# Startup reworked: split table loads, low weight halves on GpSimd, a separate start schedule on the tensor engine, shorter lag, last layer-1 pair in native fp32

A Trainium2 kernel in raw Bass, reviewed for correctness before it was run.

## The reference

~~~python
import numpy as np
import jax
import jax.numpy as jnp
def _softmax(x, axis=-1):
    return jax.nn.softmax(x, axis=axis)
def _gelu(x):
    return jax.nn.gelu(x, approximate=True)
def _silu(x):
    return jax.nn.silu(x)
def _sigmoid(x):
    return jax.nn.sigmoid(x)
def _layernorm(x, axis=-1, eps=1e-05):
    m = jnp.mean(x, axis=axis, keepdims=True)
    v = jnp.var(x, axis=axis, keepdims=True)
    return (x - m) / jnp.sqrt(v + eps)
def _scatter_add(tgt, idx, src, axis=0):
    return tgt.at[idx].add(src)
def _segment_sum(src, seg, n):
    return jax.ops.segment_sum(src, seg, n)
kernel_name = 'mk_rec_standalone_d1_rec_r8_242de6'
def setup_inputs(seed: int=0):
    np.random.seed(seed)
    _w = jnp.asarray
    def _rec_inputs():
        import jax
        import jax.numpy as jnp
        _rk = jax.random.key(seed)
        r_x = -0.000718957 + 1.00057 * jax.random.normal(jax.random.fold_in(_rk, 1), (512, 40, 32), jnp.float32)
        return r_x
    r_x = _rec_inputs()
    def _L0_rec_setup():
        import jax, jax.numpy as jnp
        import numpy as np
        B, F0, D = (256, 40, 32)
        LAYER0, LAYER1 = (128, 128)
        key = jax.random.key(seed)
        k1, k2, k3 = jax.random.split(key, 3)
        x = jax.random.normal(k1, (B, F0, D), dtype=jnp.float32)
        W0 = jax.random.normal(k2, (F0, F0, LAYER0), dtype=jnp.float32) * 0.05
        b0 = jnp.zeros((LAYER0,), dtype=jnp.float32)
        W1 = jax.random.normal(k3, (F0, LAYER0 // 2, LAYER1), dtype=jnp.float32) * 0.05
        b1 = jnp.zeros((LAYER1,), dtype=jnp.float32)
        return {'x': x, 'W0': W0, 'b0': b0, 'W1': W1, 'b1': b1}
    _L0_rec_all = _L0_rec_setup()
    _L0_rec_in = {k: v for k, v in _L0_rec_all.items() if k in ('W0', 'b0', 'W1', 'b1')}
    del _L0_rec_all
    return {'r_x': r_x, 'L0_rec_W0': _L0_rec_in['W0'], 'L0_rec_b0': _L0_rec_in['b0'], 'L0_rec_W1': _L0_rec_in['W1'], 'L0_rec_b1': _L0_rec_in['b1']}
def reference(r_x, L0_rec_W0, L0_rec_b0, L0_rec_W1, L0_rec_b1):
    import jax
    import jax.numpy as jnp
    def _L0_rec_ref(x, W0, b0, W1, b1):
        import jax, jax.numpy as jnp
        import numpy as np
        B, F0, D = (256, 40, 32)
        LAYER0, LAYER1 = (128, 128)
        h0 = jax.nn.relu(jnp.einsum('bid,bjd,ijs->bsd', x, x, W0) + b0[None, :, None])
        half = LAYER0 // 2
        next_hidden, direct0 = (h0[:, :half, :], h0[:, half:, :])
        direct1 = jax.nn.relu(jnp.einsum('bid,bjd,ijs->bsd', x, next_hidden, W1) + b1[None, :, None])
        result = jnp.concatenate([direct0, direct1], axis=1)
        return jnp.sum(result, axis=-1)
    y = _L0_rec_ref(r_x, L0_rec_W0, L0_rec_b0, L0_rec_W1, L0_rec_b1)
    return y
_drawn_inputs = setup_inputs
def setup_inputs(seed=0):
    import zlib
    import numpy as np
    out = dict(_drawn_inputs(seed))
    spreads = {'L0_rec_b0': (0.0, 0.312), 'L0_rec_b1': (0.0, 0.1)}
    factors = {}
    for name, (base, spread) in spreads.items():
        noise = np.random.default_rng([zlib.crc32(name.encode()), seed]).standard_normal(out[name].shape)
        drawn = base * np.exp(spread * noise) if base else spread * noise
        out[name] = jnp.asarray(drawn.astype(out[name].dtype))
    for name, factor in factors.items():
        out[name] = (out[name] * factor).astype(out[name].dtype)
    return out
~~~

## The kernel before

This version passed the check below.

~~~python
from contextlib import ExitStack
import numpy as np
import concourse.bass as bass
from concourse import mybir
B, F, D = 512, 40, 32
S0, S1 = 128, 128
HALF = S0 // 2
N = B * D
NC = 512
CHUNKS = N // NC
BC = NC // D
XR = 2 * F
ROT = 128 // F
K0 = ROT * F
T0 = (F // 2 + 1) // ROT
K1 = 128
T1 = F * HALF // K1
T = T0 + T1
POOL, DVE, NATIVE = "pool", "dve", "native"
LAG = 6
RING = 3
BC_SLOTS, PROD_SLOTS, HI_SLOTS, LO_SLOTS = 3, 6, 14, 7
def _0(i, mode=DVE):
    return (0, tuple(t for t in (2 * i, 2 * i + 1) if t < T0), mode, 2 if i < 2 else 1)
def _1(i, mode=POOL):
    return (1, (2 * i, 2 * i + 1), mode, 0)
FULL = [_0(2), _1(0), _1(1), _0(3), _1(2), _1(3), _1(4), _1(5), _0(0), _1(6), _1(7), _0(1), _1(8), _1(9)]
PLACES = len(FULL)
def only(ahead, modes={}):
    return [p[:2] + (modes.get(p[3], p[2]), p[3]) if p[3] in ahead else None for p in FULL]
PHASES = {
    "pre": only((2,), {2: NATIVE}),
    "first": only((1, 2), {1: NATIVE}),
    "full": FULL,
    "late": only((0, 1)),
    "last": only((0,)),
}
PHASE_OF = {-2: "pre", -1: "first", CHUNKS - 2: "late", CHUNKS - 1: "last"}
WAYS = (POOL, DVE, NATIVE)
def phase_of(c):
    return PHASE_OF.get(c, "full") if isinstance(c, int) else "full"
def counted(phase, k, ways):
    return sum(p is not None and p[2] in ways for p in PHASES[phase][:k])
def done(c, k=PLACES, ways=WAYS):
    if isinstance(c, int):
        return sum(counted(phase_of(b), PLACES, ways) for b in range(-2, c)) + counted(phase_of(c), k, ways)
    before = counted("pre", PLACES, ways) + counted("first", PLACES, ways) + counted("full", k, ways)
    return counted("full", PLACES, ways) * c + before
def slot(u, k, slots):
    return ((1 + u) % RING * PLACES + k) % slots
def last_user(c, k, slots, ways):
    while True:
        k -= slots
        if k < 0:
            c, k = c - 1, k + PLACES
        if isinstance(c, int) and c < -2:
            return None
        pair = PHASES[phase_of(c)][k]
        if pair is not None and pair[2] in ways:
            return c, k, pair[2]
def rows_of(layer):
    return K1 if layer else K0
def sel_tables():
    sel = np.zeros((XR, T, 128), np.float32)
    for half in range(2):
        for t in range(T0):
            for p in range(K0):
                sel[2 * ((p // ROT + ROT * t + p % ROT) % F) + half, t, p] = 1
        for t in range(T1):
            for p in range(K1):
                sel[2 * (2 * t + p // HALF) + half, T0 + t, p] = 1
    p = np.arange(128)
    flags = np.stack([p % 2 == 1, p % ROT > 0, p % ROT < ROT - 1], 1).astype(np.float32)
    return sel, flags
def build(nc, xT, w0_ij, w0_ji, w1, b0, b1, sel_dram, flags_dram, yT):
    f32, f32r = mybir.dt.float32, mybir.dt.float32r
    ALU, ACT = mybir.AluOpType, mybir.ActivationFunctionType
    AX = mybir.AxisListType.X
    with ExitStack() as ctx:
        def sb(name, shape, dt=f32):
            return ctx.enter_context(nc.sbuf_tensor(name, shape, dt))
        def ps(name, shape):
            return ctx.enter_context(nc.psum_tensor(name, shape, f32))
        def sem(name):
            return ctx.enter_context(nc.semaphore(name))
        w = sb("w", [128, T, S0])
        w_hi = sb("w_hi", [128, T, S0], f32r)
        w_lo = sb("w_lo", [128, T, S0], f32r)
        sel = sb("sel", [XR, T, 128], f32r)
        flags = sb("flags", [128, 3])
        bias0 = sb("bias0", [128, 1])
        bias0h = sb("bias0h", [128, 1])
        bias1 = sb("bias1", [128, 1])
        x_rows = sb("x_rows", [XR, RING, NC])
        x_cut = sb("x_cut", [XR, NC], f32r)
        x_half = sb("x_half", [XR, RING, NC], f32r)
        x_left = sb("x_left", [128, RING, NC])
        h = sb("h", [128, RING, NC])
        direct0 = sb("direct0", [128, RING, NC])
        direct1 = sb("direct1", [128, RING, NC])
        prod = sb("prod", [128, PROD_SLOTS, 2, NC])
        prod_hi = sb("prod_hi", [128, HI_SLOTS, 2, NC], f32r)
        prod_lo = sb("prod_lo", [128, LO_SLOTS, 2, NC], f32r)
        y0 = sb("y0", [128, B])
        y1 = sb("y1", [128, B])
        flat = prod[:].rearrange("p s e n -> p (s e n)")
        sel_in = flat[:XR, :T * 128].rearrange("p (t s) -> p t s", s=128)
        w0_back = flat[:, T * 128:(T + T0) * 128].rearrange("p (t s) -> p t s", s=S0)
        bc = ps("bc", [128, BC_SLOTS, 2, NC])
        acc0 = ps("acc0", [128, NC])
        acc1 = ps("acc1", [128, NC])
        sel_loaded, w0_loaded, w1_loaded, bias_loaded = sem("sel_loaded"), sem("w0_loaded"), sem("w1_loaded"), sem("bias_loaded")
        x_rows_loaded = [sem(f"x_rows_loaded{i}") for i in range(RING)]
        x_left_loaded = [sem(f"x_left_loaded{i}") for i in range(RING)]
        sel_ready = sem("sel_ready")
        w0_summed, w0_hi_ready, w0_ready = sem("w0_summed"), sem("w0_hi_ready"), sem("w0_ready")
        w1_hi_ready, w1_ready = sem("w1_hi_ready"), sem("w1_ready")
        x_cut_ready = sem("x_cut_ready")
        x_half_ready = sem("x_half_ready")
        bc_ready = sem("bc_ready")
        prod_ready = sem("prod_ready")
        hi_ready = sem("hi_ready")
        pool_lo_ready = sem("pool_lo_ready")
        dve_lo_ready = sem("dve_lo_ready")
        pair_done = sem("pair_done")
        h_ready = sem("h_ready")
        direct0_ready = sem("direct0_ready")
        direct1_ready = sem("direct1_ready")
        y_ready = sem("y_ready")
        y_stored = sem("y_stored")
        block = ctx.enter_context(nc.Block())
        def turns(engine, turn):
            turn(-2, -3, 0)
            turn(-1, -2, 0)
            turn(0, -1, 0)
            loops = (CHUNKS - 3) // RING
            with engine.Fori(0, loops) as it:
                for u in range(RING):
                    turn(it * RING + (1 + u), u, it)
            for c in range(1 + RING * loops, CHUNKS):
                turn(c, (c - 1) % RING, (c - 1) // RING)
        def ring(u, ahead=0):
            return (1 + u + ahead) % RING
        def filling(u, it, ahead):
            return it + ((1 + u + ahead) // RING + 1)
        def has_layer0(c):
            return not isinstance(c, int) or -1 <= c < CHUNKS - 1
        def has_before(c):
            return not isinstance(c, int) or c >= 1
        def makes_x(c):
            return not isinstance(c, int) or -1 <= c < CHUNKS - 3
        def wait_halves_free(engine, c, k, slots):
            user = last_user(c, k, slots, (POOL, DVE))
            if user is not None:
                engine.wait_ge(pair_done, done(user[0], user[1] + 1))
        @block.sync
        def _(sp):
            def load_chunk(c, i):
                x_of = xT[:, bass.ds(c * NC, NC)].unsqueeze(1)
                sp.dma_start(x_rows[:, i, :], x_of.broadcast_to([F, 2, NC])).then_inc(x_rows_loaded[i], 16)
                sp.dma_start(x_left[:K0, i, :], x_of.broadcast_to([F, ROT, NC])).then_inc(x_left_loaded[i], 16)
            sp.dma_start(sel_in, sel_dram).then_inc(sel_loaded, 16)
            for c in range(RING):
                load_chunk(c, c)
            def refill(c, i):
                sp.wait_ge(x_half_ready, c - (RING - 1))
                sp.wait_ge(prod_ready, done(c - (RING + 1)))
                load_chunk(c, i)
            loops = (CHUNKS - RING - 1) // RING
            refill(RING, 0)
            with sp.Fori(0, loops) as it:
                for u in range(RING):
                    refill(it * RING + (RING + 1 + u), (1 + u) % RING)
            for c in range(RING + 1 + RING * loops, CHUNKS):
                refill(c, c % RING)
            sp.wait_ge(y_ready, 1)
            sp.dma_start(yT[:HALF, :], y0[HALF:, :]).then_inc(y_stored, 16)
            sp.dma_start(yT[HALF:, :], y1[:]).then_inc(y_stored, 16)
            sp.wait_ge(y_stored, 32)
        @block.gpsimd
        def _(pool):
            def halve(c, i):
                pool.wait_ge(x_cut_ready, c + 1)
                nc.gpsimd.tensor_tensor(x_half[:, i, :], x_rows[:, i, :], x_cut[:].bitcast(f32),
                                        ALU.subtract).then_inc(x_half_ready, 1)
            halve(0, 0)
            halve(1, 1)
            def turn(c, u, it):
                for k, pair in enumerate(PHASES[phase_of(c)]):
                    if pair is not None and pair[2] == POOL:
                        p, hi, lo = slot(u, k, PROD_SLOTS), slot(u, k, HI_SLOTS), slot(u, k, LO_SLOTS)
                        pool.wait_ge(hi_ready, done(c, k + 1, (POOL, DVE)))
                        wait_halves_free(pool, c, k, LO_SLOTS)
                        nc.gpsimd.tensor_tensor(prod_lo[:, lo], prod[:, p], prod_hi[:, hi].bitcast(f32),
                                                ALU.subtract).then_inc(pool_lo_ready, 1)
                    if k == X_AT and makes_x(c):
                        if has_before(c) or c == 0:
                            pool.wait_ge(bc_ready, done(c))
                        halve(c + 3, ring(u, 3))
            turns(pool, turn)
        @block.scalar
        def _(act):
            act.dma_start(w[:K0, :T0, :], w0_ij).then_inc(w0_loaded, 16)
            act.dma_start(w0_back[:K0], w0_ji).then_inc(w0_loaded, 16)
            act.dma_start(flags[:], flags_dram).then_inc(bias_loaded, 16)
            act.dma_start(bias0[:], b0).then_inc(bias_loaded, 16)
            act.dma_start(bias0h[:HALF], b0[:HALF]).then_inc(bias_loaded, 16)
            act.dma_start(bias0h[HALF:], b0[:HALF]).then_inc(bias_loaded, 16)
            act.dma_start(bias1[:], b1).then_inc(bias_loaded, 16)
            act.dma_start(w[:, T0:, :], w1).then_inc(w1_loaded, 16)
            def cut(c, i, times):
                act.wait_ge(x_rows_loaded[i], times * 16)
                if not isinstance(c, int) or c > 0:
                    act.wait_ge(x_half_ready, c)
                nc.scalar.activation(x_cut[:], x_rows[:, i, :], ACT.Copy, scale=flags[:XR, 0:1]).then_inc(x_cut_ready, 1)
            act.wait_ge(bias_loaded, 80)
            cut(0, 0, 1)
            act.wait_ge(sel_loaded, 16)
            nc.scalar.copy(sel[:], sel_in).then_inc(sel_ready, 1)
            act.wait_ge(w0_summed, 1)
            nc.scalar.copy(w_hi[:K0, :T0, :], w[:K0, :T0, :]).then_inc(w0_hi_ready, 1)
            cut(1, 1, 1)
            def read_acc0(c, i, pairs):
                act.wait_ge(pair_done, pairs)
                nc.scalar.activation(h[:HALF, i, :], acc0[:HALF, :], ACT.Relu, bias=bias0h[:HALF])
                nc.scalar.activation(h[HALF:, i, :], acc0[:HALF, :], ACT.Relu, bias=bias0h[HALF:]).then_inc(h_ready, 1)
                nc.scalar.activation(direct0[HALF:, i, :], acc0[HALF:, :], ACT.Relu, bias=bias0[HALF:]).then_inc(direct0_ready, 1)
            def read_acc1(c, i):
                act.wait_ge(pair_done, done(c))
                nc.scalar.activation(direct1[:, i, :], acc1[:], ACT.Relu, bias=bias1[:]).then_inc(direct1_ready, 1)
            def turn(c, u, it):
                for k, pair in enumerate(PHASES[phase_of(c)]):
                    if pair is not None and pair[2] != NATIVE:
                        layer, tiles, mode, ahead = pair
                        rows, nt, hi = rows_of(layer), len(tiles), slot(u, k, HI_SLOTS)
                        act.wait_ge(prod_ready, done(c, k + 1))
                        wait_halves_free(act, c, k, HI_SLOTS)
                        of = bc[:rows, slot(u, k, BC_SLOTS), :nt, :] if mode == DVE else prod[:rows, slot(u, k, PROD_SLOTS), :nt, :]
                        nc.scalar.copy(prod_hi[:rows, hi, :nt, :], of).then_inc(hi_ready, 1)
                    if k == ACC1_AT and has_before(c):
                        read_acc1(c - 1, ring(u, -1))
                    if k == ACC0_AT and has_layer0(c):
                        read_acc0(c + 1, ring(u, 1), done(c, LAYER0_END))
                    if k == X_AT and makes_x(c):
                        cut(c + 3, ring(u, 3), filling(u, it, 3))
                if isinstance(c, int) and c == -1:
                    act.wait_ge(w1_loaded, 16)
                    nc.scalar.copy(w_hi[:, T0:, :], w[:, T0:, :]).then_inc(w1_hi_ready, 1)
                if isinstance(c, int) and c == CHUNKS - 1:
                    read_acc1(c, ring(u))
            turns(act, turn)
        @block.vector
        def _(dve):
            dve.wait_ge(w0_loaded, 32)
            dve.wait_ge(bias_loaded, 80)
            for t, flag in ((0, 1), (T0 - 1, 2)):
                nc.vector.scalar_tensor_tensor(w[:K0, t, :], w0_back[:K0, t, :], flags[:K0, flag:flag + 1],
                                               w[:K0, t, :], ALU.mult, ALU.add)
            nc.vector.tensor_tensor(w[:K0, 1:T0 - 1, :], w[:K0, 1:T0 - 1, :], w0_back[:K0, 1:T0 - 1, :],
                                    ALU.add).then_inc(w0_summed, 1)
            dve.wait_ge(w0_hi_ready, 1)
            nc.vector.tensor_tensor(w_lo[:K0, :T0, :], w[:K0, :T0, :], w_hi[:K0, :T0, :].bitcast(f32),
                                    ALU.subtract).then_inc(w0_ready, 1)
            def reduce0(c, i):
                dve.wait_ge(direct0_ready, c + 1)
                nc.vector.tensor_reduce(y0[HALF:, bass.ds(c * BC, BC)],
                                        direct0[HALF:, i, :].rearrange("p (b d) -> p b d", d=D), AX, ALU.add)
            def reduce1(c, i):
                dve.wait_ge(direct1_ready, c + 1)
                return nc.vector.tensor_reduce(y1[:, bass.ds(c * BC, BC)],
                                               direct1[:, i, :].rearrange("p (b d) -> p b d", d=D), AX, ALU.add)
            def low(c, u, k, tiles):
                nt, hi, lo = len(tiles), slot(u, k, HI_SLOTS), slot(u, k, LO_SLOTS)
                dve.wait_ge(hi_ready, done(c, k + 1, (POOL, DVE)))
                wait_halves_free(dve, c, k, LO_SLOTS)
                nc.vector.tensor_tensor(prod_lo[:K0, lo, :nt, :], bc[:K0, slot(u, k, BC_SLOTS), :nt, :],
                                        prod_hi[:K0, hi, :nt, :].bitcast(f32), ALU.subtract).then_inc(dve_lo_ready, 1)
            def turn(c, u, it):
                places = PHASES[phase_of(c)]
                owed = None
                for k, pair in enumerate(places):
                    if pair is not None:
                        layer, tiles, mode, ahead = pair
                        rows, nt, i = rows_of(layer), len(tiles), ring(u, ahead)
                        b, p = slot(u, k, BC_SLOTS), slot(u, k, PROD_SLOTS)
                        dve.wait_ge(bc_ready, done(c, k + 1))
                        if layer == 0 and tiles[0] == 0:
                            dve.wait_ge(x_left_loaded[i], filling(u, it, ahead) * 16)
                        if layer == 1 and tiles[0] == 0:
                            dve.wait_ge(h_ready, c + 1)
                        if mode != DVE:
                            user = last_user(c, k, PROD_SLOTS, (POOL, NATIVE))
                            if user is not None and user[2] == POOL:
                                dve.wait_ge(pool_lo_ready, done(user[0], user[1] + 1, (POOL,)))
                            elif user is not None:
                                dve.wait_ge(pair_done, done(user[0], user[1] + 1))
                        fixed = (h if layer else x_left)[:rows, i, :].unsqueeze(1).broadcast_to([rows, nt, NC])
                        to = bc[:rows, b, :nt, :] if mode == DVE else prod[:rows, p, :nt, :]
                        nc.vector.tensor_tensor(to, bc[:rows, b, :nt, :], fixed, ALU.mult).then_inc(prod_ready, 1)
                        if mode == DVE:
                            owed = k
                    if owed is not None and (owed < k or k + 1 == PLACES or places[k + 1] is None):
                        low(c, u, owed, places[owed][1])
                        owed = None
                    if k == REDUCE0_AT and has_layer0(c):
                        reduce0(c + 1, ring(u, 1))
                    if k == REDUCE1_AT and has_before(c):
                        reduce1(c - 1, ring(u, -1))
                if isinstance(c, int) and c == -1:
                    dve.wait_ge(w1_hi_ready, 1)
                    nc.vector.tensor_tensor(w_lo[:, T0:, :], w[:, T0:, :], w_hi[:, T0:, :].bitcast(f32),
                                            ALU.subtract).then_inc(w1_ready, 1)
                if isinstance(c, int) and c == CHUNKS - 1:
                    reduce1(c, ring(u)).then_inc(y_ready, 1)
            turns(dve, turn)
        @block.tensor
        def _(pe):
            def broadcast(c, u, k):
                pair = PHASES[phase_of(c)][k]
                if pair is None:
                    return
                layer, tiles, mode, ahead = pair
                i, b = ring(u, ahead), slot(u, k, BC_SLOTS)
                if layer == 0 and tiles[0] == 0:
                    pe.wait_ge(x_half_ready, c + ahead + 1)
                user = last_user(c, k, BC_SLOTS, WAYS)
                if user is not None and user[2] == DVE:
                    pe.wait_ge(dve_lo_ready, done(user[0], user[1] + 1, (DVE,)))
                elif user is not None:
                    pe.wait_ge(prod_ready, done(user[0], user[1] + 1))
                for e, t in enumerate(tiles):
                    last = nc.tensor.matmul(bc[:rows_of(layer), b, e, :], sel[:, layer * T0 + t, :rows_of(layer)],
                                            x_half[:, i, :], start=True, stop=True)
                last.then_inc(bc_ready, 1)
            def contract(c, u, k):
                pair = PHASES[phase_of(c)][k]
                if pair is None:
                    return
                layer, tiles, mode, ahead = pair
                rows, acc = rows_of(layer), acc1 if layer else acc0
                p, hi, lo = slot(u, k, PROD_SLOTS), slot(u, k, HI_SLOTS), slot(u, k, LO_SLOTS)
                first, final = tiles[0] == 0, tiles[-1] == (T1 if layer else T0) - 1
                if first and layer == 0:
                    if isinstance(c, int) and c == -2:
                        pe.wait_ge(w0_ready, 1)
                    else:
                        pe.wait_ge(direct0_ready, c + ahead)
                if first and layer == 1:
                    if isinstance(c, int) and c == 0:
                        pe.wait_ge(w1_ready, 1)
                    else:
                        pe.wait_ge(direct1_ready, c)
                if mode == NATIVE:
                    pe.wait_ge(prod_ready, done(c, k + 1))
                    for e, t in enumerate(tiles):
                        last = nc.tensor.matmul(acc[:], w[:rows, layer * T0 + t, :], prod[:rows, p, e, :],
                                                start=(first and e == 0), stop=(final and e == len(tiles) - 1))
                else:
                    pe.wait_ge(hi_ready, done(c, k + 1, (POOL, DVE)))
                    for e, t in enumerate(tiles):
                        nc.tensor.matmul(acc[:], w_hi[:rows, layer * T0 + t, :], prod_hi[:rows, hi, e, :],
                                         start=(first and e == 0), stop=False)
                        nc.tensor.matmul(acc[:], w_lo[:rows, layer * T0 + t, :], prod_hi[:rows, hi, e, :],
                                         start=False, stop=False)
                    lo_ready = pool_lo_ready if mode == POOL else dve_lo_ready
                    pe.wait_ge(lo_ready, done(c, k + 1, (mode,)))
                    for e, t in enumerate(tiles):
                        last = nc.tensor.matmul(acc[:], w_hi[:rows, layer * T0 + t, :], prod_lo[:rows, lo, e, :],
                                                start=False, stop=(final and e == len(tiles) - 1))
                last.then_inc(pair_done, 1)
            pe.wait_ge(sel_ready, 1)
            def turn(c, u, it):
                if isinstance(c, int) and c == -2:
                    for k in range(LAG):
                        broadcast(c, u, k)
                for k in range(PLACES):
                    if k + LAG < PLACES:
                        broadcast(c, u, k + LAG)
                    elif not isinstance(c, int) or c < CHUNKS - 1:
                        broadcast(c + 1, u + 1, k + LAG - PLACES)
                    contract(c, u, k)
            turns(pe, turn)
LAYER0_END = 1 + next(k for k, p in enumerate(FULL) if p[0] == 0 and p[1][-1] == T0 - 1)
ACC1_AT = 4
ACC0_AT = 8
REDUCE1_AT = 6
REDUCE0_AT = 10
X_AT = 11
def kernel(r_x, L0_rec_W0, L0_rec_b0, L0_rec_W1, L0_rec_b1):
    import concourse.bacc as bacc
    from concourse.bass_utils import run_bass_kernel_spmd
    f32 = mybir.dt.float32
    x, w0, w1 = np.asarray(r_x), np.asarray(L0_rec_W0), np.asarray(L0_rec_W1)
    p, q = np.ogrid[:K0, :T0]
    i = p // ROT + 0 * q
    j = (i + ROT * q + p % ROT) % F
    sel, flags = sel_tables()
    arrays = {
        "x_dram": np.ascontiguousarray(x.transpose(1, 0, 2).reshape(F, N)),
        "w0_ij_dram": np.ascontiguousarray(w0[i, j]),
        "w0_ji_dram": np.ascontiguousarray(w0[j, i]),
        "w1_dram": np.ascontiguousarray(w1.reshape(T1, K1, S1).transpose(1, 0, 2)),
        "b0_dram": np.asarray(L0_rec_b0).reshape(S0, 1),
        "b1_dram": np.asarray(L0_rec_b1).reshape(S1, 1),
        "sel_dram": sel,
        "flags_dram": flags,
    }
    nc = bacc.Bacc("TRN2", target_bir_lowering=False, num_devices=1)
    d = {k: nc.dram_tensor(k, v.shape, f32, kind="ExternalInput").ap() for k, v in arrays.items()}
    y = nc.dram_tensor("y_dram", (S0 - HALF + S1, B), f32, kind="ExternalOutput").ap()
    build(nc, d["x_dram"], d["w0_ij_dram"], d["w0_ji_dram"], d["w1_dram"], d["b0_dram"],
          d["b1_dram"], d["sel_dram"], d["flags_dram"], y)
    r = run_bass_kernel_spmd(nc, [arrays], core_ids=[0])
    return np.ascontiguousarray(r.results[0]["y_dram"].T)
~~~

## The change

The change aims to shorten the time before the steady loop and to lighten the steady loop itself. Flags and biases come in one small DMA. The selection table is loaded and rounded in a layer-0 part and a layer-1 part, so the first broadcasts need only the first part, and both `w_lo` subtractions move to GpSimd. TensorE runs the two short opening turns from one list with its own `START_LAG`, then keeps a lag of five. The last layer-1 pair is contracted as plain fp32 from `prod`, which saves an ACT copy, a Pool subtraction and several matmuls per chunk.

~~~diff
--- before.py
+++ after.py
@@ -16,16 +16,17 @@
 K1 = 128
 T1 = F * HALF // K1
 T = T0 + T1
 POOL, DVE, NATIVE = "pool", "dve", "native"
-LAG = 6
+LAG = 5
+START_LAG = 3
 RING = 3
 BC_SLOTS, PROD_SLOTS, HI_SLOTS, LO_SLOTS = 3, 6, 14, 7
 def _0(i, mode=DVE):
     return (0, tuple(t for t in (2 * i, 2 * i + 1) if t < T0), mode, 2 if i < 2 else 1)
 def _1(i, mode=POOL):
     return (1, (2 * i, 2 * i + 1), mode, 0)
-FULL = [_0(2), _1(0), _1(1), _0(3), _1(2), _1(3), _1(4), _1(5), _0(0), _1(6), _1(7), _0(1), _1(8), _1(9)]
+FULL = [_0(2), _1(0), _1(1), _0(3), _1(2), _1(3), _1(4), _1(5), _0(0), _1(6), _1(7), _0(1), _1(8), _1(9, NATIVE)]
 PLACES = len(FULL)
 def only(ahead, modes={}):
     return [p[:2] + (modes.get(p[3], p[2]), p[3]) if p[3] in ahead else None for p in FULL]
 PHASES = {
@@ -71,9 +72,9 @@
                 sel[2 * (2 * t + p // HALF) + half, T0 + t, p] = 1
     p = np.arange(128)
     flags = np.stack([p % 2 == 1, p % ROT > 0, p % ROT < ROT - 1], 1).astype(np.float32)
     return sel, flags
-def build(nc, xT, w0_ij, w0_ji, w1, b0, b1, sel_dram, flags_dram, yT):
+def build(nc, xT, w0_ij, w0_ji, w1, sel_dram, columns_dram, yT):
     f32, f32r = mybir.dt.float32, mybir.dt.float32r
     ALU, ACT = mybir.AluOpType, mybir.ActivationFunctionType
     AX = mybir.AxisListType.X
     with ExitStack() as ctx:
@@ -86,12 +87,11 @@
         w = sb("w", [128, T, S0])
         w_hi = sb("w_hi", [128, T, S0], f32r)
         w_lo = sb("w_lo", [128, T, S0], f32r)
         sel = sb("sel", [XR, T, 128], f32r)
-        flags = sb("flags", [128, 3])
-        bias0 = sb("bias0", [128, 1])
-        bias0h = sb("bias0h", [128, 1])
-        bias1 = sb("bias1", [128, 1])
+        columns = sb("columns", [128, 6])
+        is_low, rotated, short = (columns[:, i:i + 1] for i in range(3))
+        bias0, bias0h, bias1 = (columns[:, i:i + 1] for i in range(3, 6))
         x_rows = sb("x_rows", [XR, RING, NC])
         x_cut = sb("x_cut", [XR, NC], f32r)
         x_half = sb("x_half", [XR, RING, NC], f32r)
         x_left = sb("x_left", [128, RING, NC])
@@ -108,14 +108,16 @@
         w0_back = flat[:, T * 128:(T + T0) * 128].rearrange("p (t s) -> p t s", s=S0)
         bc = ps("bc", [128, BC_SLOTS, 2, NC])
         acc0 = ps("acc0", [128, NC])
         acc1 = ps("acc1", [128, NC])
-        sel_loaded, w0_loaded, w1_loaded, bias_loaded = sem("sel_loaded"), sem("w0_loaded"), sem("w1_loaded"), sem("bias_loaded")
+        columns_loaded, sel0_loaded, sel1_loaded = sem("columns_loaded"), sem("sel0_loaded"), sem("sel1_loaded")
+        w0_loaded, w1_loaded = sem("w0_loaded"), sem("w1_loaded")
         x_rows_loaded = [sem(f"x_rows_loaded{i}") for i in range(RING)]
         x_left_loaded = [sem(f"x_left_loaded{i}") for i in range(RING)]
         sel_ready = sem("sel_ready")
-        w0_summed, w0_hi_ready, w0_ready = sem("w0_summed"), sem("w0_hi_ready"), sem("w0_ready")
-        w1_hi_ready, w1_ready = sem("w1_hi_ready"), sem("w1_ready")
+        w0_summed = sem("w0_summed")
+        w_hi_ready = sem("w_hi_ready")
+        w_lo_ready = sem("w_lo_ready")
         x_cut_ready = sem("x_cut_ready")
         x_half_ready = sem("x_half_ready")
         bc_ready = sem("bc_ready")
         prod_ready = sem("prod_ready")
@@ -158,11 +160,14 @@
             def load_chunk(c, i):
                 x_of = xT[:, bass.ds(c * NC, NC)].unsqueeze(1)
                 sp.dma_start(x_rows[:, i, :], x_of.broadcast_to([F, 2, NC])).then_inc(x_rows_loaded[i], 16)
                 sp.dma_start(x_left[:K0, i, :], x_of.broadcast_to([F, ROT, NC])).then_inc(x_left_loaded[i], 16)
-            sp.dma_start(sel_in, sel_dram).then_inc(sel_loaded, 16)
-            for c in range(RING):
-                load_chunk(c, c)
+            sp.dma_start(columns[:], columns_dram).then_inc(columns_loaded, 16)
+            load_chunk(0, 0)
+            sp.dma_start(sel_in[:, :T0, :], sel_dram[:, :T0, :]).then_inc(sel0_loaded, 16)
+            load_chunk(1, 1)
+            sp.dma_start(sel_in[:, T0:, :], sel_dram[:, T0:, :]).then_inc(sel1_loaded, 16)
+            load_chunk(2, 2)
             def refill(c, i):
                 sp.wait_ge(x_half_ready, c - (RING - 1))
                 sp.wait_ge(prod_ready, done(c - (RING + 1)))
                 load_chunk(c, i)
@@ -183,9 +188,15 @@
                 pool.wait_ge(x_cut_ready, c + 1)
                 nc.gpsimd.tensor_tensor(x_half[:, i, :], x_rows[:, i, :], x_cut[:].bitcast(f32),
                                         ALU.subtract).then_inc(x_half_ready, 1)
             halve(0, 0)
+            pool.wait_ge(w_hi_ready, 1)
+            nc.gpsimd.tensor_tensor(w_lo[:K0, :T0, :], w[:K0, :T0, :], w_hi[:K0, :T0, :].bitcast(f32),
+                                    ALU.subtract).then_inc(w_lo_ready, 1)
             halve(1, 1)
+            pool.wait_ge(w_hi_ready, 2)
+            nc.gpsimd.tensor_tensor(w_lo[:, T0:, :], w[:, T0:, :], w_hi[:, T0:, :].bitcast(f32),
+                                    ALU.subtract).then_inc(w_lo_ready, 1)
             def turn(c, u, it):
                 for k, pair in enumerate(PHASES[phase_of(c)]):
                     if pair is not None and pair[2] == POOL:
                         p, hi, lo = slot(u, k, PROD_SLOTS), slot(u, k, HI_SLOTS), slot(u, k, LO_SLOTS)
@@ -201,34 +212,33 @@
         @block.scalar
         def _(act):
             act.dma_start(w[:K0, :T0, :], w0_ij).then_inc(w0_loaded, 16)
             act.dma_start(w0_back[:K0], w0_ji).then_inc(w0_loaded, 16)
-            act.dma_start(flags[:], flags_dram).then_inc(bias_loaded, 16)
-            act.dma_start(bias0[:], b0).then_inc(bias_loaded, 16)
-            act.dma_start(bias0h[:HALF], b0[:HALF]).then_inc(bias_loaded, 16)
-            act.dma_start(bias0h[HALF:], b0[:HALF]).then_inc(bias_loaded, 16)
-            act.dma_start(bias1[:], b1).then_inc(bias_loaded, 16)
             act.dma_start(w[:, T0:, :], w1).then_inc(w1_loaded, 16)
             def cut(c, i, times):
                 act.wait_ge(x_rows_loaded[i], times * 16)
                 if not isinstance(c, int) or c > 0:
                     act.wait_ge(x_half_ready, c)
-                nc.scalar.activation(x_cut[:], x_rows[:, i, :], ACT.Copy, scale=flags[:XR, 0:1]).then_inc(x_cut_ready, 1)
-            act.wait_ge(bias_loaded, 80)
+                nc.scalar.activation(x_cut[:], x_rows[:, i, :], ACT.Copy, scale=is_low[:XR]).then_inc(x_cut_ready, 1)
+            act.wait_ge(columns_loaded, 16)
             cut(0, 0, 1)
-            act.wait_ge(sel_loaded, 16)
-            nc.scalar.copy(sel[:], sel_in).then_inc(sel_ready, 1)
+            act.wait_ge(sel0_loaded, 16)
+            nc.scalar.copy(sel[:, :T0, :], sel_in[:, :T0, :]).then_inc(sel_ready, 1)
             act.wait_ge(w0_summed, 1)
-            nc.scalar.copy(w_hi[:K0, :T0, :], w[:K0, :T0, :]).then_inc(w0_hi_ready, 1)
+            nc.scalar.copy(w_hi[:K0, :T0, :], w[:K0, :T0, :]).then_inc(w_hi_ready, 1)
             cut(1, 1, 1)
+            act.wait_ge(sel1_loaded, 16)
+            nc.scalar.copy(sel[:, T0:, :], sel_in[:, T0:, :]).then_inc(sel_ready, 1)
+            act.wait_ge(w1_loaded, 16)
+            nc.scalar.copy(w_hi[:, T0:, :], w[:, T0:, :]).then_inc(w_hi_ready, 1)
             def read_acc0(c, i, pairs):
                 act.wait_ge(pair_done, pairs)
                 nc.scalar.activation(h[:HALF, i, :], acc0[:HALF, :], ACT.Relu, bias=bias0h[:HALF])
                 nc.scalar.activation(h[HALF:, i, :], acc0[:HALF, :], ACT.Relu, bias=bias0h[HALF:]).then_inc(h_ready, 1)
                 nc.scalar.activation(direct0[HALF:, i, :], acc0[HALF:, :], ACT.Relu, bias=bias0[HALF:]).then_inc(direct0_ready, 1)
             def read_acc1(c, i):
                 act.wait_ge(pair_done, done(c))
-                nc.scalar.activation(direct1[:, i, :], acc1[:], ACT.Relu, bias=bias1[:]).then_inc(direct1_ready, 1)
+                nc.scalar.activation(direct1[:, i, :], acc1[:], ACT.Relu, bias=bias1).then_inc(direct1_ready, 1)
             def turn(c, u, it):
                 for k, pair in enumerate(PHASES[phase_of(c)]):
                     if pair is not None and pair[2] != NATIVE:
                         layer, tiles, mode, ahead = pair
@@ -242,26 +252,20 @@
                     if k == ACC0_AT and has_layer0(c):
                         read_acc0(c + 1, ring(u, 1), done(c, LAYER0_END))
                     if k == X_AT and makes_x(c):
                         cut(c + 3, ring(u, 3), filling(u, it, 3))
-                if isinstance(c, int) and c == -1:
-                    act.wait_ge(w1_loaded, 16)
-                    nc.scalar.copy(w_hi[:, T0:, :], w[:, T0:, :]).then_inc(w1_hi_ready, 1)
                 if isinstance(c, int) and c == CHUNKS - 1:
                     read_acc1(c, ring(u))
             turns(act, turn)
         @block.vector
         def _(dve):
             dve.wait_ge(w0_loaded, 32)
-            dve.wait_ge(bias_loaded, 80)
-            for t, flag in ((0, 1), (T0 - 1, 2)):
-                nc.vector.scalar_tensor_tensor(w[:K0, t, :], w0_back[:K0, t, :], flags[:K0, flag:flag + 1],
+            dve.wait_ge(columns_loaded, 16)
+            for t, flag in ((0, rotated), (T0 - 1, short)):
+                nc.vector.scalar_tensor_tensor(w[:K0, t, :], w0_back[:K0, t, :], flag[:K0],
                                                w[:K0, t, :], ALU.mult, ALU.add)
             nc.vector.tensor_tensor(w[:K0, 1:T0 - 1, :], w[:K0, 1:T0 - 1, :], w0_back[:K0, 1:T0 - 1, :],
                                     ALU.add).then_inc(w0_summed, 1)
-            dve.wait_ge(w0_hi_ready, 1)
-            nc.vector.tensor_tensor(w_lo[:K0, :T0, :], w[:K0, :T0, :], w_hi[:K0, :T0, :].bitcast(f32),
-                                    ALU.subtract).then_inc(w0_ready, 1)
             def reduce0(c, i):
                 dve.wait_ge(direct0_ready, c + 1)
                 nc.vector.tensor_reduce(y0[HALF:, bass.ds(c * BC, BC)],
                                         direct0[HALF:, i, :].rearrange("p (b d) -> p b d", d=D), AX, ALU.add)
@@ -305,12 +309,8 @@
                     if k == REDUCE0_AT and has_layer0(c):
                         reduce0(c + 1, ring(u, 1))
                     if k == REDUCE1_AT and has_before(c):
                         reduce1(c - 1, ring(u, -1))
-                if isinstance(c, int) and c == -1:
-                    dve.wait_ge(w1_hi_ready, 1)
-                    nc.vector.tensor_tensor(w_lo[:, T0:, :], w[:, T0:, :], w_hi[:, T0:, :].bitcast(f32),
-                                            ALU.subtract).then_inc(w1_ready, 1)
                 if isinstance(c, int) and c == CHUNKS - 1:
                     reduce1(c, ring(u)).then_inc(y_ready, 1)
             turns(dve, turn)
         @block.tensor
@@ -322,8 +322,10 @@
                 layer, tiles, mode, ahead = pair
                 i, b = ring(u, ahead), slot(u, k, BC_SLOTS)
                 if layer == 0 and tiles[0] == 0:
                     pe.wait_ge(x_half_ready, c + ahead + 1)
+                if isinstance(c, int) and c == 0 and layer == 1 and tiles[0] == 0:
+                    pe.wait_ge(sel_ready, 2)
                 user = last_user(c, k, BC_SLOTS, WAYS)
                 if user is not None and user[2] == DVE:
                     pe.wait_ge(dve_lo_ready, done(user[0], user[1] + 1, (DVE,)))
                 elif user is not None:
@@ -341,14 +343,16 @@
                 p, hi, lo = slot(u, k, PROD_SLOTS), slot(u, k, HI_SLOTS), slot(u, k, LO_SLOTS)
                 first, final = tiles[0] == 0, tiles[-1] == (T1 if layer else T0) - 1
                 if first and layer == 0:
                     if isinstance(c, int) and c == -2:
-                        pe.wait_ge(w0_ready, 1)
+                        pe.wait_ge(w0_summed, 1)
                     else:
                         pe.wait_ge(direct0_ready, c + ahead)
+                    if isinstance(c, int) and c == -1:
+                        pe.wait_ge(w_lo_ready, 1)
                 if first and layer == 1:
                     if isinstance(c, int) and c == 0:
-                        pe.wait_ge(w1_ready, 1)
+                        pe.wait_ge(w_lo_ready, 2)
                     else:
                         pe.wait_ge(direct1_ready, c)
                 if mode == NATIVE:
                     pe.wait_ge(prod_ready, done(c, k + 1))
@@ -370,16 +374,27 @@
                 last.then_inc(pair_done, 1)
             pe.wait_ge(sel_ready, 1)
             def turn(c, u, it):
                 if isinstance(c, int) and c == -2:
-                    for k in range(LAG):
-                        broadcast(c, u, k)
+                    start()
+                    return
+                if isinstance(c, int) and c == -1:
+                    return
                 for k in range(PLACES):
                     if k + LAG < PLACES:
                         broadcast(c, u, k + LAG)
                     elif not isinstance(c, int) or c < CHUNKS - 1:
                         broadcast(c + 1, u + 1, k + LAG - PLACES)
                     contract(c, u, k)
+            def start():
+                here = [(c, c - 1, k) for c in (-2, -1) for k in range(PLACES) if PHASES[phase_of(c)][k]]
+                ahead = here + [(0, -1, k) for k in range(LAG)]
+                for n in range(len(here)):
+                    for at in ahead[:START_LAG + 1] if n == 0 else ahead[START_LAG + n:START_LAG + n + 1]:
+                        broadcast(*at)
+                    contract(*here[n])
+                for at in ahead[START_LAG + len(here):]:
+                    broadcast(*at)
             turns(pe, turn)
 LAYER0_END = 1 + next(k for k, p in enumerate(FULL) if p[0] == 0 and p[1][-1] == T0 - 1)
 ACC1_AT = 4
 ACC0_AT = 8
@@ -394,21 +409,20 @@
     p, q = np.ogrid[:K0, :T0]
     i = p // ROT + 0 * q
     j = (i + ROT * q + p % ROT) % F
     sel, flags = sel_tables()
+    b0, b1 = np.asarray(L0_rec_b0), np.asarray(L0_rec_b1)
     arrays = {
         "x_dram": np.ascontiguousarray(x.transpose(1, 0, 2).reshape(F, N)),
         "w0_ij_dram": np.ascontiguousarray(w0[i, j]),
         "w0_ji_dram": np.ascontiguousarray(w0[j, i]),
         "w1_dram": np.ascontiguousarray(w1.reshape(T1, K1, S1).transpose(1, 0, 2)),
-        "b0_dram": np.asarray(L0_rec_b0).reshape(S0, 1),
-        "b1_dram": np.asarray(L0_rec_b1).reshape(S1, 1),
         "sel_dram": sel,
-        "flags_dram": flags,
+        "columns_dram": np.concatenate([flags, np.stack([b0, np.tile(b0[:HALF], 2), b1], 1)], 1),
     }
     nc = bacc.Bacc("TRN2", target_bir_lowering=False, num_devices=1)
     d = {k: nc.dram_tensor(k, v.shape, f32, kind="ExternalInput").ap() for k, v in arrays.items()}
     y = nc.dram_tensor("y_dram", (S0 - HALF + S1, B), f32, kind="ExternalOutput").ap()
-    build(nc, d["x_dram"], d["w0_ij_dram"], d["w0_ji_dram"], d["w1_dram"], d["b0_dram"],
-          d["b1_dram"], d["sel_dram"], d["flags_dram"], y)
+    build(nc, d["x_dram"], d["w0_ij_dram"], d["w0_ji_dram"], d["w1_dram"], d["sel_dram"],
+          d["columns_dram"], y)
     r = run_bass_kernel_spmd(nc, [arrays], core_ids=[0])
     return np.ascontiguousarray(r.results[0]["y_dram"].T)
~~~

## The check

The check is the build for the chip, then a run in the instruction-level simulator with its race detector on. The run must end, and the outputs must be finite and agree with the reference within bounds. The ways it can end:

A. it passes
B. a data race: two accesses to the same memory (SBUF, PSUM or DRAM) that nothing orders, a PSUM bank conflict among them
C. a semaphore race: a wait that different increments can meet, or an increment or clear that is not ordered with a wait and can change what the wait sees
D. deadlock or hang: instructions wait on each other for ever, whether the build finds the cycle, the simulator stops, or the run times out
E. NaN or inf turns up in an output or on the way
F. wrong values: finite, but they differ from the reference by more than the check allows
G. a read of memory that was never written or still holds another tile's data, or an access out of bounds
H. the build refuses the kernel: no space, an operand or instruction that the hardware rules do not allow, or a check of the builder such as low-precision accumulation
I. the chip stops the program with an error

## The review, before the run

**1. `prod` and the staging views (least trust).** `sel_in` and `w0_back` are views of `prod`. A slot holds 2·512 = 1024 words.
- The layer-0 part of `sel_in` is words 0–895, and the layer-1 part is words 896–3455, on partitions 0–79.
- `w0_back` is words 3456–4351.

The native opening products use these slots:
- (-2,8): (14+8)%6 = 4.
- (-2,11): 25%6 = 1.
- (-1,0): slot 4.
- (-1,3): slot 1.

Slot 1 is words 1024–2047, inside the layer-1 part of `sel_in`.

Before the change, one `sel_ready` covered the whole table, so `bc_ready` implied that `sel_in` was free. Now TensorE starts after `pe.wait_ge(sel_ready, 1)`, which covers only `sel[:, :T0, :]`.

DVE at (-2,11) waits for `bc_ready` 2. Its `last_user(-2, 11, 6, ...)` steps to k=5 (None), then to c=-3, and returns None. No other wait applies.

The second `sel_in` DMA signals `sel1_loaded`, which only ACT awaits. ACT reads that part after `w0_summed`, the `w_hi` copy and `cut(1, 1, 1)`. The first wait for `sel_ready` 2 is at broadcast (0,1), far too late. So the DVE write to slot 1 is unordered against both the DMA write and the ACT read. The times are also close, so the layer-1 table could be truly damaged.

**2. Start schedule on TensorE.** `here` is (-2,8), (-2,11), (-1,0), (-1,3), (-1,8), (-1,11). At n=0, `ahead[:START_LAG + 1]` issues four broadcasts before the first `contract`.
- Broadcast (-1,3) shares its bank pair with (-1,0), so it waits for `prod_ready` ≥ done(-1,1) = 3.
- The third product, (-1,0), reuses the prod slot of (-2,8). DVE waits there for `pair_done` ≥ done(-2,9) = 1.
- Only contract (-2,8) gives that increment, and it follows broadcast (-1,3) in TensorE's order.

This is a cycle. The old order put contract (-2,8) before broadcast (-1,3).

A second cycle lies behind it:
- Broadcast (0,0) precedes contract (-1,3) and waits for `dve_lo_ready` 2.
- That low half follows DVE's `reduce0(0)`, which needs `direct0_ready` 1.
- ACT gives that only after `pair_done` 4, which is contract (-1,3).

**Which comes first.** DVE completes (-2,8) and (-2,11) before it blocks at (-1,0). The `sel1` DMA and the ACT copy do not depend on the blocked pair. The conflicting accesses therefore take place before everything stops, and a detector that checks accesses as they happen reports the race first. A detector that reports only after the run would leave the hang as the first failure.

**3. `w0_back` against slot 4.** DVE reads words up to 4351 and then writes slot 4 at (-2,8). The wait on `w0_hi_ready` between them is gone. This is write-after-read on one in-order engine, a lesser doubt.

**Checked and found safe.**
- `w_hi_ready`, `w_lo_ready` and `sel_ready` each have one producer engine and two ordered increments, so waits for 1 and 2 are unambiguous.
- `w_lo` on Pool: `pool.wait_ge(w_hi_ready, 1)` follows `w0_summed`, and the second waits for 2, after ACT's `w1_loaded`.
- Native pair k=13: `w_lo_ready` 2 implies `w1` is loaded. ACT and Pool skip the pair, and all counts derive from `PHASES`. The next user of its slot is (c+1,5), which waits for `pair_done` done(c,14).
- Steady `LAG = 5`: broadcast (c,6) precedes contract (c,1), and ACT's `read_acc1` needs only broadcasts up to (c,4). Contract (c,8) follows broadcast (c,13). No cycle found.
- `columns` is [128, 6] in the order flags, b0, doubled b0, b1. The slices match their uses.
- PSUM is six banks for `bc` plus two accumulators. The start and stop flags still bracket each group.
- Native fp32 does not lower precision.

Chances: A 1%, B 56%, C 1%, D 38%, E 0.5%, F 1.5%, G 1%, H 1%, I 0%.
Forecast: B

## The result

The version failed with a data race.

~~~text
RaceCondition: Single-core race (core 0)
WRITE(prod) without proper synchronization with prior op READ(prod) which is DVE instruction #2, but this WRITE is only synchronized with DVE instructions through #0.
Prior Instruction I-1043 : DVE TensorScalarPtr out=[dt.float32@w_set+768:[[3456, 120], [1, 128]]] in=[dt.float32@prod_set+4224:[[6144, 120], [1, 128]], dt.float32@columns_set+2:[[6, 120], [1, 1]], dt.float32@w_set+768:[[3456, 120], [1, 128]]] op0=AluOpType.mult reverse0=False op1=AluOpType.add reverse1=False apply_transpose=False is_tensor_scalar_addr=False is_scalar_tensor_tensor=True is_tensor_tensor_scan=False negate_second_output=False 
Current Instruction I-1047 : DVE TensorTensor wait:S[x_left_loaded0]>=16 out=[dt.float32@prod_set+4096:[[6144, 120], [1, 1024]]] in=[dt.float32@bc_set+1024:[[3072, 120], [1, 1024]], dt.float32@x_left_set:[[1536, 120], [0, 2], [1, 512]]] op=AluOpType.mult  update:S[prod_ready]++1
~~~

## The repair

A later version passed the same check. Against the failing version:

~~~diff
--- before.py
+++ after.py
@@ -18,7 +18,6 @@
 T = T0 + T1
 POOL, DVE, NATIVE = "pool", "dve", "native"
 LAG = 5
-START_LAG = 3
 RING = 3
 BC_SLOTS, PROD_SLOTS, HI_SLOTS, LO_SLOTS = 3, 6, 14, 7
 def _0(i, mode=DVE):
@@ -27,16 +26,14 @@
     return (1, (2 * i, 2 * i + 1), mode, 0)
 FULL = [_0(2), _1(0), _1(1), _0(3), _1(2), _1(3), _1(4), _1(5), _0(0), _1(6), _1(7), _0(1), _1(8), _1(9, NATIVE)]
 PLACES = len(FULL)
-def only(ahead, modes={}):
-    return [p[:2] + (modes.get(p[3], p[2]), p[3]) if p[3] in ahead else None for p in FULL]
+START = [_0(i, NATIVE)[:3] + (1,) for i in range(4)] + [_0(0), _0(1)]
 PHASES = {
-    "pre": only((2,), {2: NATIVE}),
-    "first": only((1, 2), {1: NATIVE}),
+    "first": [None] * (PLACES - len(START)) + START,
     "full": FULL,
-    "late": only((0, 1)),
-    "last": only((0,)),
+    "late": [p if p[3] < 2 else None for p in FULL],
+    "last": [p if p[3] < 1 else None for p in FULL],
 }
-PHASE_OF = {-2: "pre", -1: "first", CHUNKS - 2: "late", CHUNKS - 1: "last"}
+PHASE_OF = {-1: "first", CHUNKS - 2: "late", CHUNKS - 1: "last"}
 WAYS = (POOL, DVE, NATIVE)
 def phase_of(c):
     return PHASE_OF.get(c, "full") if isinstance(c, int) else "full"
@@ -44,8 +41,8 @@
     return sum(p is not None and p[2] in ways for p in PHASES[phase][:k])
 def done(c, k=PLACES, ways=WAYS):
     if isinstance(c, int):
-        return sum(counted(phase_of(b), PLACES, ways) for b in range(-2, c)) + counted(phase_of(c), k, ways)
-    before = counted("pre", PLACES, ways) + counted("first", PLACES, ways) + counted("full", k, ways)
+        return sum(counted(phase_of(b), PLACES, ways) for b in range(-1, c)) + counted(phase_of(c), k, ways)
+    before = counted("first", PLACES, ways) + counted("full", k, ways)
     return counted("full", PLACES, ways) * c + before
 def slot(u, k, slots):
     return ((1 + u) % RING * PLACES + k) % slots
@@ -54,7 +51,7 @@
         k -= slots
         if k < 0:
             c, k = c - 1, k + PLACES
-        if isinstance(c, int) and c < -2:
+        if isinstance(c, int) and c < -1:
             return None
         pair = PHASES[phase_of(c)][k]
         if pair is not None and pair[2] in ways:
@@ -95,15 +92,16 @@
         x_cut = sb("x_cut", [XR, NC], f32r)
         x_half = sb("x_half", [XR, RING, NC], f32r)
         x_left = sb("x_left", [128, RING, NC])
-        h = sb("h", [128, RING, NC])
-        direct0 = sb("direct0", [128, RING, NC])
-        direct1 = sb("direct1", [128, RING, NC])
+        outputs = sb("outputs", [128, 3, RING, NC])
+        h = outputs[:, 0]
+        direct0 = outputs[:, 1]
+        direct1 = outputs[:, 2]
         prod = sb("prod", [128, PROD_SLOTS, 2, NC])
         prod_hi = sb("prod_hi", [128, HI_SLOTS, 2, NC], f32r)
         prod_lo = sb("prod_lo", [128, LO_SLOTS, 2, NC], f32r)
         y0 = sb("y0", [128, B])
         y1 = sb("y1", [128, B])
-        flat = prod[:].rearrange("p s e n -> p (s e n)")
+        flat = outputs[:].rearrange("p o i n -> p (o i n)")
         sel_in = flat[:XR, :T * 128].rearrange("p (t s) -> p t s", s=128)
         w0_back = flat[:, T * 128:(T + T0) * 128].rearrange("p (t s) -> p t s", s=S0)
         bc = ps("bc", [128, BC_SLOTS, 2, NC])
@@ -132,7 +130,6 @@
         y_stored = sem("y_stored")
         block = ctx.enter_context(nc.Block())
         def turns(engine, turn):
-            turn(-2, -3, 0)
             turn(-1, -2, 0)
             turn(0, -1, 0)
             loops = (CHUNKS - 3) // RING
@@ -147,6 +144,11 @@
             return it + ((1 + u + ahead) // RING + 1)
         def has_layer0(c):
             return not isinstance(c, int) or -1 <= c < CHUNKS - 1
+        def layer0_end(c):
+            return 1 + max(k for k, p in enumerate(PHASES[phase_of(c)])
+                           if p is not None and p[0] == 0 and p[3] == 1)
+        def at(c, place):
+            return PLACES - 1 if isinstance(c, int) and c == -1 else place
         def has_before(c):
             return not isinstance(c, int) or c >= 1
         def makes_x(c):
@@ -249,8 +251,8 @@
                         nc.scalar.copy(prod_hi[:rows, hi, :nt, :], of).then_inc(hi_ready, 1)
                     if k == ACC1_AT and has_before(c):
                         read_acc1(c - 1, ring(u, -1))
-                    if k == ACC0_AT and has_layer0(c):
-                        read_acc0(c + 1, ring(u, 1), done(c, LAYER0_END))
+                    if k == at(c, ACC0_AT) and has_layer0(c):
+                        read_acc0(c + 1, ring(u, 1), done(c, layer0_end(c)))
                     if k == X_AT and makes_x(c):
                         cut(c + 3, ring(u, 3), filling(u, it, 3))
                 if isinstance(c, int) and c == CHUNKS - 1:
@@ -265,6 +267,7 @@
                                                w[:K0, t, :], ALU.mult, ALU.add)
             nc.vector.tensor_tensor(w[:K0, 1:T0 - 1, :], w[:K0, 1:T0 - 1, :], w0_back[:K0, 1:T0 - 1, :],
                                     ALU.add).then_inc(w0_summed, 1)
+            dve.wait_ge(w0_summed, 1)
             def reduce0(c, i):
                 dve.wait_ge(direct0_ready, c + 1)
                 nc.vector.tensor_reduce(y0[HALF:, bass.ds(c * BC, BC)],
@@ -301,12 +304,13 @@
                         fixed = (h if layer else x_left)[:rows, i, :].unsqueeze(1).broadcast_to([rows, nt, NC])
                         to = bc[:rows, b, :nt, :] if mode == DVE else prod[:rows, p, :nt, :]
                         nc.vector.tensor_tensor(to, bc[:rows, b, :nt, :], fixed, ALU.mult).then_inc(prod_ready, 1)
-                        if mode == DVE:
-                            owed = k
-                    if owed is not None and (owed < k or k + 1 == PLACES or places[k + 1] is None):
+                    if owed is not None:
+                        low(c, u, owed, places[owed][1])
+                    owed = k if pair is not None and pair[2] == DVE else None
+                    if owed is not None and (k + 1 == PLACES or places[k + 1] is None):
                         low(c, u, owed, places[owed][1])
                         owed = None
-                    if k == REDUCE0_AT and has_layer0(c):
+                    if k == at(c, REDUCE0_AT) and has_layer0(c):
                         reduce0(c + 1, ring(u, 1))
                     if k == REDUCE1_AT and has_before(c):
                         reduce1(c - 1, ring(u, -1))
@@ -343,11 +347,11 @@
                 p, hi, lo = slot(u, k, PROD_SLOTS), slot(u, k, HI_SLOTS), slot(u, k, LO_SLOTS)
                 first, final = tiles[0] == 0, tiles[-1] == (T1 if layer else T0) - 1
                 if first and layer == 0:
-                    if isinstance(c, int) and c == -2:
+                    if isinstance(c, int) and c + ahead == 0:
                         pe.wait_ge(w0_summed, 1)
                     else:
                         pe.wait_ge(direct0_ready, c + ahead)
-                    if isinstance(c, int) and c == -1:
+                    if isinstance(c, int) and c + ahead == 1:
                         pe.wait_ge(w_lo_ready, 1)
                 if first and layer == 1:
                     if isinstance(c, int) and c == 0:
@@ -374,28 +378,16 @@
                 last.then_inc(pair_done, 1)
             pe.wait_ge(sel_ready, 1)
             def turn(c, u, it):
-                if isinstance(c, int) and c == -2:
-                    start()
-                    return
-                if isinstance(c, int) and c == -1:
-                    return
-                for k in range(PLACES):
+                start = PLACES - len(START) if isinstance(c, int) and c == -1 else 0
+                for k in range(start, start + LAG if start else 0):
+                    broadcast(c, u, k)
+                for k in range(start, PLACES):
                     if k + LAG < PLACES:
                         broadcast(c, u, k + LAG)
                     elif not isinstance(c, int) or c < CHUNKS - 1:
                         broadcast(c + 1, u + 1, k + LAG - PLACES)
                     contract(c, u, k)
-            def start():
-                here = [(c, c - 1, k) for c in (-2, -1) for k in range(PLACES) if PHASES[phase_of(c)][k]]
-                ahead = here + [(0, -1, k) for k in range(LAG)]
-                for n in range(len(here)):
-                    for at in ahead[:START_LAG + 1] if n == 0 else ahead[START_LAG + n:START_LAG + n + 1]:
-                        broadcast(*at)
-                    contract(*here[n])
-                for at in ahead[START_LAG + len(here):]:
-                    broadcast(*at)
             turns(pe, turn)
-LAYER0_END = 1 + next(k for k, p in enumerate(FULL) if p[0] == 0 and p[1][-1] == T0 - 1)
 ACC1_AT = 4
 ACC0_AT = 8
 REDUCE1_AT = 6
~~~

## Which parts matter

Each of these was run through the same check:

- only the part of the repair at lines 47 to 100 (from `return sum(counted(phase_of(b), PLACES, ways) for b in range(-2, c)) +`) of the failing version: failed with a data race ("PsumBankConflict: PSUM bank conflict (core 0): DVE READ(bc) and the earlier PE WRITE(bc) both use PSUM bank 2, partitions 0-31, and nothing orders them: the earlier instruction is PE instruction #5 and engine DVE is only synchronized with PE instructions through #2. Two engines may not access one 2048-byte PSUM bank within the same 32-partition quadrant at the same time, reads included and whether or not their bytes overlap (here partitions 0-119 on PE and 0-119 on DVE): the bank is one single-ported RAM per partition and the hardware does not arbitrate.")
- only the part of the repair at lines 150 to 268 (from `def has_before(c):`) of the failing version: failed with a data race, as before
- the repair without its part at lines 106 to 135 (from `flat = prod[:].rearrange("p s e n -> p (s e n)")`) of the failing version: was refused by the build ("ValueError: I-1093: sem-ge-imm wait on semaphore #123 (h_ready) compares with -1, which the hardware reads as unsigned 4294967295. A wait value must be between 0 and 2147483647. /   line 420, in kernel: r = run_bass_kernel_spmd(nc, [arrays], core_ids=[0])")
- the repair without its part at lines 304 to 346 (from `if mode == DVE:`) of the failing version: deadlocked ("DeadlockException: Deadlock detected! / simulate(): machine quiescent with 34 timeline(s) still parked — deadlock: /   core 0 I-1053: parked on SemWait { wait: SyncWait { sync_type: semaphore, id: 124, ant_name: Some("direct0_ready"), wait_mode: sem_ge_imm, wait_value: Some(1), wait_reg: None }, receive_overhead_ns: 7 }")

## Why

**The two accesses.** T0 is 7 and T is 27, so `w0_back` is the view of `prod` at words 27·128 = 3456 to 4351. Its last tile, t = 6, starts at 3456 + 6·128 = 4224. That is the `prod_set+4224` read of I-1043, the second `scalar_tensor_tensor` of the weight sum.

I-1047 writes 1024 words from `prod_set+4096`, which is product slot 4. In the first turn c is -2 and u is -3, and the first occupied place is k = 8. The slot is ((1 - 3) % 3 · 14 + 8) % 6 = 22 % 6 = 4. The message's wait on `x_left_loaded0` fits this place too. The write covers words 4096–5119, and so tiles 5 and 6 of `w0_back`.

**The order that was lost.** Before the change DVE ran `dve.wait_ge(w0_hi_ready, 1)` ahead of its turns. ACT raised that semaphore only after `act.wait_ge(w0_summed, 1)`, so DVE learned that its own weight sum had completed. Moving the `w_lo` subtraction to GpSimd took this wait away.

What remains before I-1047 does not lead back to `w0_summed`:
- `bc_ready` 1 comes from broadcast (-2,8), which needs `x_half_ready` 1 and `sel_ready` 1.
- Pool and ACT give those two without waiting for `w0_summed`.
- `last_user` returns None for this slot, so there is no wait on an earlier product. The wait on `x_left_loaded0` is for an input DMA that does not depend on the weight sum.

Hence the write is "only synchronized with DVE instructions through #0", while the read is #2.

**What the repair does.** It moves the staging area: `flat = outputs[:]...` lies over `h`, `direct0` and `direct1`. DVE's products no longer touch `sel_in` or `w0_back`. By the code this is a cure. The repair also adds `dve.wait_ge(w0_summed, 1)`, which by itself orders the named pair.

That wait is not enough. The part at lines 150 to 268 contains it, and its run still failed with a data race. The pair is not printed. The code leaves one candidate in `prod`: place (-2,11) writes slot 25 % 6 = 1, words 1024–2047. The layer-1 part of `sel_in` is words 896–3455, and nothing orders its DMA or ACT's second `sel` copy against that write. Moving the staging area removes this pair too.

**The rest of the repair.** `START`, the new counts, `at`, `layer0_end`, the `owed` change and the removal of `start()` do not order the reported pair. They replace the opening schedule, which by counting could not finish. In `start()`, broadcast (-1,3) precedes contract (-2,8) and waits for the third `prod_ready`. DVE's product (-1,0) would give that, but it first waits for `pair_done` 1, which contract (-2,8) gives. No printed run shows this cycle; the failing version's run reported the race.

**What the partial runs decide.**
- Lines 47 to 100 alone: `last_user` stops below chunk -1 while the phases still hold chunk -2. Broadcasts (-2,11) and (-1,0) then lack their slot waits, and the bank conflict belongs to that mix.
- Without lines 106 to 135: `turn(-2, -3, 0)` stays, now in the "full" phase, and `dve.wait_ge(h_ready, c + 1)` becomes -1. The refusal does not test the staging move.
- Without lines 304 to 346: `reduce0` stays at place 10 in turn -1. It waits there for `direct0_ready` 1, which needs the pair at place 11 that DVE has not yet multiplied.

No run isolates the staging move, or the full repair without the added wait. By the code the move alone would remove both `prod` pairs (not run).

## On a chip

For the reported pair nothing shown settles harm: it is a write after a read on one engine, the Trainium skill's "TensorE: Matmul & The Clock Gate" calls the Vector queue strict FIFO, and the stale data measured in "VectorE: DVE Perf Modes" is read-after-write. The slot-1 write against the `sel_in` DMA and ACT's copy crosses engines and could damage the selection table, and the wait cycle in `start()` would hang the kernel; both rest on the code, and no printed run shows either.

## The review in hindsight

The forecast B is right, but the deciding step was item 1, the slot-1 write against the layer-1 part of `sel_in`. The tool reported the pair of item 3 instead. The review had that pair exactly: `w0_back` up to word 4351, slot 4 at (-2,8), and the lost wait on `w0_hi_ready`. It ranked it low with "This is write-after-read on one in-order engine, a lesser doubt."

That step leaned, without checking, on engine order counting as synchronization. Two things spoke against it. Engines with deep pipelines often need waits even against themselves, and the deleted line had been the only path by which DVE waited for its own sum before this product. Place (-2,8) also comes before (-2,11) in DVE's order, so this pair is met first.

Item 1 stands by the code. The run with the added `w0_summed` wait still raced, which fits it without proving it. The two cycles also follow from the counts, and the judgement that a race would be reported before the hang was borne out.

## What to carry to other kernels

When work moves from one engine to another, list every ordering the removed wait gave, including that of the engine with its own earlier instructions. The detector used here reports an unsynchronized write after a read on a single engine. Where a staging area is a view of a working buffer, compute word ranges and slots for the first writes, and find the wait that covers each staged reader. Splitting one ready signal into parts needs the same check, since a wait for the first part no longer says that the whole area is free.
